# A change to a kernel

A Trainium2 kernel in raw Bass. Each change is traced through the code before it is run; then its result is given, and at the end why.

## The inputs

From the reference program:

~~~python
kernel_name = 'mk_conv_attn_hybrid_d2_conv_nchw256_r4_d4c63b'
~~~

The reference program's inputs, by name, type and shape:

~~~text
x: float32 [4, 64, 16, 16]
L0_conv_proj1_w: float32 [64, 64]
L0_conv_proj1_b: float32 [64]
L0_conv_conv0_w: float32 [64, 1, 5, 5]
L0_conv_conv0_b: float32 [64]
L0_conv_inproj_w: float32 [64, 64]
L0_conv_inproj_b: float32 [64]
L0_conv_dw_w: float32 [64, 1, 3, 3]
L0_conv_dw_b: float32 [64]
L0_conv_ln_g: float32 [64]
L0_conv_ln_b: float32 [64]
L0_conv_off_w: float32 [64, 144]
L0_conv_off_b: float32 [144]
L0_conv_mask_w: float32 [64, 72]
L0_conv_mask_b: float32 [72]
L0_conv_outproj_w: float32 [64, 64]
L0_conv_outproj_b: float32 [64]
L0_conv_conv_w: float32 [64, 64]
L0_conv_conv_b: float32 [64]
L0_conv_proj2_w: float32 [64, 64]
L0_conv_proj2_b: float32 [64]
L1_attn_att_w: float32 [192]
L1_attn_z_w: float32 [64, 128]
L1_attn_z_b: float32 [64]
L1_attn_r_w: float32 [64, 128]
L1_attn_r_b: float32 [64]
L1_attn_f_w: float32 [64, 128]
L1_attn_f_b: float32 [64]
L1_ffn_router_w: float32 [8, 64]
L1_ffn_w1: float32 [8, 64, 64]
L1_ffn_b1: float32 [8, 64]
L1_ffn_w2: float32 [8, 64, 64]
L1_ffn_b2: float32 [8, 64]
~~~

## The kernel

This version passes the check below. Parts that the changes do not touch are left out, as marked.

~~~python
import math
from contextlib import ExitStack
import concourse.bass as bass
from concourse import mybir
ALU = mybir.AluOpType
ACT = mybir.ActivationFunctionType
AX_X = mybir.AxisListType.X
F32 = mybir.dt.float32
BF16 = mybir.dt.bfloat16
I32 = mybir.dt.int32
P = 128
B, C, H, W = 4, 64, 16, 16
BL = 2
BH = B // BL
HW = H * W
N = BL * HW
IT = HW // P
G, GC, K3 = 8, 8, 3
NPT = K3 * K3
XL = 4
XQ = W // XL
XG = XL * G
VW = XL * C
OM = 3 * G * NPT
E = 8
EP = E // 2
# ... lines 27 to 33 left out
TILE = 32
TG = P // TILE
PE5, PE3 = 20, 9
AR = 3
POOLED = (3, 4)
# ... lines 39 to 45 stand in the diff
    ("proj1", P), ("w5", 25), ("w3", 9), ("b_proj1", 1), ("b_conv0", 1), ("b_dw", 1), ("g_ln", 1), ("b_ln", 1),
    ("eps", 1), ("one", 1), ("minus_one", 1), ("b_proj2", 1), ("b_outproj", 1), ("b_conv", 1), ("wb", 1), ("wc", 1),
    ("b_z", 1), ("b_r", 1), ("b_f", 1), ("b1", EP), ("later", 2), ("ident2", C),
    ("ident", P), ("wa", BH), ("center", P), ("mean", P),
# ... lines 50 to 55 left out
COL = {}
# ... lines 57 to 61 left out
CUTS = [0, COL["ident"][0], COL["inproj"][0], COL["outproj_t"][0], COL["w1"][0], NCOL]
def conv_attn_moe(nc, A_x, A_w, v_dram, out):
    ctx = ExitStack()
    with ctx:
        def sb(name, shape, dt=F32):
            return ctx.enter_context(nc.sbuf_tensor(name, shape, dt))
        def sem(name):
            return ctx.enter_context(nc.semaphore(name))
        wts = sb("wts", [P, NCOL])
        def w(name, a=0, b=None, p0=0, p1=P):
            at, width = COL[name]
            return wts[p0:p1, at + a:at + (width if b is None else b)]
        def half(bh):
            return bh * 64, bh * 64 + 64
# ... lines 76 to 78 left out
        ident4 = sb("ident4", [P, TILE])
        center4 = sb("center4", [P, 2, C])
        cenh = sb("cenh", [P, P])
        w_oc = sb("w_oc", [P, P])
# ... lines 83 to 95 stand in the diff
        h_dense = sb("h_dense", [P, BL, VWX, H, XQ])
        b_dwc = sb("b_dwc", [P, 1])
# ... lines 98 to 112 left out
        over_sum = sb("over_sum", [P, BL])
        far = sb("far", [1, BL], I32)
        ym = sb("ym", [P, BL, K3, NPT * XG])
        terms = sb("terms", [P, BL, K3, K3, NPT * XG])
# ... lines 117 to 140 left out
        def late(*shape, place="prod"):
            size = 1
            for n in shape:
                size *= n
            whole = (prod[:, :, :, :, :].rearrange("p b y x c -> p b (y x c)") if place == "prod"
                     else terms[:, :, :, :, :].rearrange("p b x y c -> p b (x y c)"))
            assert taken[place] + size <= whole.shape[2]
            flat = whole[:, :, taken[place]:taken[place] + size]
            taken[place] += size
            return flat if len(shape) == 1 else flat.rearrange("p b (a n) -> p b a n", a=shape[0])
        t0 = late(HW, place="terms")
        xh = late(HW, place="terms")
        q = late(HW, place="terms")
# ... lines 154 to 160 stand in the diff
        zt = late(HW)
        rt = late(HW)
        ft = late(HW)
        rx_ = late(HW)
        fz_ = late(HW)
        gsum = late(HW)
        sq2 = late(HW)
# ... lines 168 to 173 stand in the diff
        h_act = prod[:, :, :, :, :].rearrange("p b y x c -> p b (y x c)")[:, :, 0:EP * BH * HW].rearrange(
            "p b (e n) -> p b e n", e=EP)
        h_cmb = late(2, BH * HW)
# ... lines 177 to 184 left out
        NT = IT * BH
# ... lines 186 to 189 left out
        p1 = sb("p1", [P, BL, NT, E])
# ... lines 191 to 194 left out
        k2 = sb("k2", [P, BL, NT])
        p2 = sb("p2", [P, BL, NT, E])
        both = sb("both", [P, BL, NT, E])
        apart = sb("apart", [P, BL, NT, E])
        gap = sb("gap", [P, BL, NT])
# ... lines 200 to 209 stand in the diff
        x_loaded = sem("x_loaded")
        pads_zero = sem("pads_zero")
        zeros_set = sem("zeros_set")
        edges_cleared = sem("edges_cleared")
        ones_set = sem("ones_set")
        idle_set = sem("idle_set")
# ... lines 216 to 219 left out
        diag3_set = sem("diag3_set")
        cenh_set = sem("cenh_set")
# ... lines 222 to 227 stand in the diff
        acc5_step = sem("acc5_step")
        taps5_done = sem("taps5_done")
# ... lines 230 to 236 left out
        h_ready = sem("h_ready")
        h_copied = sem("h_copied")
# ... lines 239 to 244 stand in the diff
        sq1_done = sem("sq1_done")
        var1_done = sem("var1_done")
# ... lines 247 to 262 left out
        a5_copied = sem("a5_copied")
# ... lines 264 to 270 left out
        over_done = sem("over_done")
        over_total = sem("over_total")
        far_set = sem("far_set")
        a5_done = sem("a5_done")
        prod_done = sem("prod_done")
# ... lines 276 to 282 left out
        d2_done = sem("d2_done")
# ... lines 284 to 286 left out
        sq2_done = sem("sq2_done")
        var2_done = sem("var2_done")
        ln2_done = sem("ln2_done")
        rstd2_done = sem("rstd2_done")
        xh_done = sem("xh_done")
# ... lines 292 to 310 left out
        z_done = sem("z_done")
        f_done = sem("f_done")
# ... lines 313 to 319 stand in the diff
        ln3_done = sem("ln3_done")
        rstd3_done = sem("rstd3_done")
        x2_done = sem("x2_done")
        base_done = sem("base_done")
        route_done = sem("route_done")
        rsub_done = sem("rsub_done")
# ... lines 326 to 330 left out
        combT_copied = sem("combT_copied")
        hid_done = sem("hid_done")
        gelu_done = sem("gelu_done")
        spread_done = sem("spread_done")
        hcmb_done = sem("hcmb_done")
# ... lines 336 to 338 left out
        w_loaded = [sem(f"w_loaded{i}") for i in range(len(CUTS) - 1)]
# ... lines 340 to 360 left out
        def row_group(r):
            return r * TILE, r * TILE + TILE
# ... lines 363 to 370 left out
        def tap3_banks(bl, first, last):
            at = QB * (1 - bl)
# ... lines 373 to 379 left out
        def hid_out(bl, ep, bh):
            at = ep % 2 * HW
            return bank(bl, bh)[:, at:at + HW]
        def hid_in(bl, ep):
            at = ep % 2 * HW
            return ps[:, bl * QB:bl * QB + BH, at:at + HW]
# ... lines 386 to 392 stand in the diff
        def slab_pair(bl, half_):
            first = SLAB_BANKS[2 * half_]
            return ps[:, first:first + 2, bl * VW:(bl + 1) * VW]
# ... lines 396 to 407 left out
        def a5_rows(bl, first, last):
            i, at = (0, first) if first < AR else (1, first - AR)
# ... lines 410 to 413 left out
        def _(sp):
            sp.dma_start(x_in[:, :, :], A_x).then_inc(x_loaded, 16)
            for i in (1, 3):
                sp.dma_start(wts[:, CUTS[i]:CUTS[i + 1]], A_w[:, CUTS[i]:CUTS[i + 1]]).then_inc(w_loaded[i], 16)
            sp.wait_ge(zeros_set, 1)
            for dy in FETCHED:
                for bh in range(BH):
                    e0, e1 = edge_rows(bh, dy)
# ... lines 422 to 427 stand in the diff
                    for bh in range(BH):
                        d0, d1_ = inner_rows(bh, dy)
                        s0 = d0 + (dy - K5 // 2) * XQ
                        sp.dma_start(v_win[d0:d1_, bl, dy, :], v_tok[s0:s0 + d1_ - d0, bl, :]).then_inc(
                            (v_above if dy < K5 // 2 else v_below)[bl], 16)
            for bl in range(BL):
                for bh in range(BH):
                    p0, p1_ = half(bh)
                    inside = v_blocks[BL * bh + bl, :, 2:2 + H, :].rearrange("q y n -> y q n")
                    sp.dma_start(inside, v_tok[p0:p1_, bl, :]).then_inc(v_stored[bl], 16)
            for bl in range(BL):
                sp.wait_ge(v_stored[bl], 16 * BH)
# ... lines 440 to 444 left out
        def _(pool):
# ... lines 446 to 468 left out
            g.tensor_scalar(cenh[:, :], w("center"), 0.5, None, ALU.mult).then_inc(cenh_set, 1)
            g.tensor_scalar(xb[:, :, :], x_in[:, :, :], w("b_proj2"), None, ALU.add).then_inc(xb_ready, 1)
            pool.wait_ge(w_loaded[2], 16)
            left = w("b_row", p1=PARTS)
            for i in range(PARTS - 1):
# ... lines 474 to 477 left out
                g.tensor_scalar(b_row_rest[:, i, :], b_row_part[:, i, :], w("later", i, i + 1, 0, PARTS), None,
                                ALU.mult).then_inc(b_row_step, 1)
                pool.wait_ge(b_row_step, 3 * i + 2)
                g.tensor_tensor(b_row_rest[:, i, :], b_row_rest[:, i, :], left, ALU.add).then_inc(b_row_step, 1)
                left = b_row_rest[:, i, :]
# ... lines 483 to 490 stand in the diff
                    pool.wait_ge(b2_step, 2 * i)
                g.tensor_copy(b2_parts[:, i, :], left).then_inc(b2_step, 1)
                if i < PARTS - 1:
                    pool.wait_ge(b2_step, 2 * i + 1)
                    g.tensor_tensor(b2_rest[:, i, :], left, b2_parts[:, i, :], ALU.subtract).then_inc(b2_step, 1)
                    left = b2_rest[:, i, :]
            pool.wait_ge(ones_set, 4)
# ... lines 498 to 502 left out
            def products(bl, dy):
# ... lines 504 to 506 left out
                weights = a5_rows_sb[:, bl, dy - AR, :].rearrange("p (d x) -> p d x", d=K5)
                g.tensor_tensor(prod[:, bl, dy, :, :].rearrange("p d (x c) -> p d x c", c=GC), win,
                                weights.unsqueeze(3).broadcast_to([P, K5, XG, GC]),
                                ALU.mult).then_inc(pool_prod_done, 1)
            def near_terms(bl):
                pool.wait_ge(ym_done, K3 * (bl + 1))
                pool.wait_ge(near_x_done, bl + 1)
                g.tensor_tensor(terms[:, bl, 1, :, :], ym[:, bl, :, :],
                                near_hat[:, bl, :].unsqueeze(1).broadcast_to([P, K3, NPT * XG]),
                                ALU.mult).then_inc(near_term_done, 1)
            near_terms(0)
            near_terms(1)
            for bl in range(BL):
# ... lines 520 to 526 stand in the diff
                    pool.wait_ge(v_stored[bl], 16 * BH)
# ... lines 528 to 536 left out
                    def hats(dst, axis, coordinate):
                        at = wts[:, bass.ds(g0 + coordinate, 1)].broadcast_to([P, NPT * XG])
# ... lines 539 to 581 left out
            for bl in range(BL):
                pool.wait_ge(prinv_done, bl + 1)
                g.tensor_copy(inv_tok[:, bl, :, :, :], prinv[:, bl, :, :].unsqueeze(3).broadcast_to([P, IT, BH, C])
# ... lines 585 to 593 stand in the diff
            LN_EXP = "natural_log_exp_and_others"
            act.dma_start(wts[:, CUTS[0]:CUTS[1]], A_w[:, CUTS[0]:CUTS[1]]).then_inc(w_loaded[0], 16)
            for i in (2, 4):
                act.dma_start(wts[:, CUTS[i]:CUTS[i + 1]], A_w[:, CUTS[i]:CUTS[i + 1]]).then_inc(w_loaded[i], 16)
            a.preload_act_table(ACT.Gelu)
            act.wait_ge(w_loaded[0], 16)
            act.wait_ge(pads_zero, 1)
            for bl in range(BL):
                act.wait_ge(proj1_done, bl + 1)
                a.activation(upad[:, bl, 2:2 + H, 2:2 + W], grid(bank(bl, 0)[:, 0:HW]), ACT.Gelu,
                             bias=w("b_proj1")).then_inc(u_ready, 1)
            a.preload_act_table_set(LN_EXP)
# ... lines 606 to 619 stand in the diff
                             hpad[:, bl, 1:1 + H, 1:1 + W].rearrange("p y (q x) -> p x y q", x=XL), ACT.Copy).then_inc(h_copied, 1)
            for bl in range(BL):
                act.wait_ge(taps3_done, bl + 1)
                a.activation(by_tap3[:, bl, 0:TG // 2, :], tap3_banks(bl, 0, TG // 2), ACT.Copy).then_inc(out3_act, 1)
            def square(bl, src, dst, ready, done, bias=0.0):
                act.wait_ge(ready, bl + 1)
                a.activation(dst[:, bl, :], src, ACT.Square, bias=bias).then_inc(done, 1)
            def inverse_std(bl, log, dst, ready, between, done, src=None):
                act.wait_ge(ready, bl + 1)
                a.activation(log[:, bl, :], bank(bl, 1)[:, HW:2 * HW] if src is None else src, ACT.Ln,
                             bias=w("eps")).then_inc(between, 1)
                act.wait_ge(between, bl + 1)
                a.activation(dst[:, bl, :], log[:, bl, :], ACT.Exp, scale=-0.5).then_inc(done, 1)
# ... lines 633 to 682 left out
            def softmax_exp(bl):
                act.wait_ge(nbias_done, bl + 1)
                for bh in range(BH):
                    for it in range(IT):
                        a.activation(pr[:, bl, bh * IT + it, :], bank(bl, bh)[:, it * HW:(it + 1) * HW], ACT.Exp,
                                     bias=nbias[:, bl, it, bh:bh + 1],
                                     accum_out=prsum[:, bl, it, bh:bh + 1]).then_inc(exp_done, 1)
            def copy_turned(bl, bh):
                act.wait_ge(pT_done, BH * bl + bh + 1)
                a.activation(prT[:, bl, bh, :], bank(bl, bh), ACT.Copy).then_inc(pT_copied_act, 1)
            def copy_inverse(bl):
                act.wait_ge(inv_row_done, bl + 1)
                a.activation(inv_row[:, bl, :], bank(bl, 0)[:, 0:HW], ACT.Copy).then_inc(inv_row_copied, 1)
            def gates(bl):
                act.wait_ge(gates_done, 2 * bl + 1)
                a.activation(rt[:, bl, :], bank(bl, 3)[:, HW:2 * HW], ACT.Tanh, bias=half_rf[:, 0:1],
                             scale=0.5).then_inc(r_done, 1)
                a.activation(zt[:, bl, :], bank(bl, 3)[:, 0:HW], ACT.Tanh, bias=w("b_z")).then_inc(z_done, 1)
# ... lines 701 to 711 stand in the diff
            copy_a5(1)
            copy_slabs(0, 0)
# ... lines 714 to 723 stand in the diff
            softmax_exp(1)
# ... lines 725 to 746 left out
        def _(dve):
# ... lines 748 to 764 left out
            def add_taps(bl):
                dve.wait_ge(conv5_done, bl + 1)
                dve.wait_ge(acc5_step, (bl + 1) * (K5 * K5 - PE5))
                v.tensor_tensor(hpad[:, bl, 1:1 + H, 1:1 + W], grid(h_ps(bl)), grid(acc5[:, bl, :]),
                                ALU.add).then_inc(h_ready, 1)
# ... lines 770 to 778 left out
            for bl in range(BL):
                dve.wait_ge(taps3_done, bl + 1)
# ... lines 781 to 787 stand in the diff
            normed1(1)
            for bl in range(BL):
                dve.wait_ge(v_done, bl + 1)
                v.tensor_copy(v_tok[:, bl, :], bank(bl, 0)[:, 0:CELLS]).then_inc(v_copied, 1)
# ... lines 792 to 831 left out
            def products(bl, dy):
                if dy == K5 // 2:
                    dve.wait_ge(v_copied, bl + 1)
# ... lines 835 to 837 left out
                win = window(bl, dy)
# ... lines 839 to 847 stand in the diff
                v.tensor_tensor(samp[:, bl, :].rearrange("p (x c) -> p x c", c=GC),
                                close_ps(bl).rearrange("p (x c) -> p x c", c=GC),
                                rsum[:, bl, :].unsqueeze(2).broadcast_to([P, XG, GC]), ALU.mult).then_inc(samp_done, 1)
            def gate_u(bl):
                dve.wait_ge(attn0_done, bl + 1)
                dve.wait_ge(u_ready, bl + 1)
                dve.wait_ge(combos_copied, 1)
                v.scalar_tensor_tensor(out=grid(zu[:, bl, :]), in0=grid(bank(bl, 2)[:, 0:HW]), scalar=b_oc[:, 0:1],
                                       in1=upad[:, bl, 2:2 + H, 2:2 + W], op0=ALU.add,
                                       op1=ALU.mult).then_inc(zu_done, 1)
# ... lines 858 to 861 left out
            def normed2(bl):
                dve.wait_ge(rstd2_done, bl + 1)
                v.tensor_tensor(xh[:, bl, :], bank(bl, 1)[:, 0:HW], rstd2[:, bl, :], ALU.mult).then_inc(xh_done, 1)
                dve.wait_ge(xh_done, bl + 1)
                v.tensor_scalar(q[:, bl, :], xh[:, bl, :], w("wc"), w("wb"), ALU.mult, ALU.add).then_inc(q_done, 1)
# ... lines 867 to 891 left out
            def scale_att(bl):
                dve.wait_ge(att_done, bl + 1)
                dve.wait_ge(inv_row_copied, bl + 1)
                v.tensor_tensor(att[:, bl, :], bank(bl, 2)[:, HW:2 * HW], inv_row[:, bl, :],
                                ALU.mult).then_inc(att_scaled, 1)
            def gated(bl):
                dve.wait_ge(r_done, bl + 1)
                v.scalar_tensor_tensor(out=rx_[:, bl, :], in0=rt[:, bl, :], scalar=0.5, in1=xh[:, bl, :], op0=ALU.mult,
                                       op1=ALU.mult).then_inc(rx_done, 1)
                dve.wait_ge(rx_done, bl + 1)
                dve.wait_ge(t0h_done, bl + 1)
                v.tensor_tensor(gsum[:, bl, :], rx_[:, bl, :], t0h[:, bl, :], ALU.add).then_inc(gsum_done, 1)
                dve.wait_ge(z_done, bl + 1)
# ... lines 905 to 914 stand in the diff
            softmax(0)
# ... lines 916 to 923 left out
            for bl in range(BL):
# ... lines 925 to 932 stand in the diff
            inverse_sums(1)
# ... lines 934 to 937 left out
            gate_u(0)
# ... lines 939 to 946 stand in the diff
            copy_turned(0, 0)
# ... lines 948 to 956 left out
            def routed(build, *outside):
# ... lines 958 to 963 left out
                steps[0] += 1
# ... lines 965 to 971 stand in the diff
            rank = w("rank").unsqueeze(1).broadcast_to([P, NT, E])
            routed(lambda b: v.tensor_reduce(rmax[:, b, :], logits(b), AX_X, ALU.max), route_done)
            for bl in range(BL):
                dve.wait_ge(route_step[bl], 1)
                v.tensor_tensor(rsub[:, bl, :, :], logits(bl), over_e(rmax, bl), ALU.subtract).then_inc(rsub_done, 1)
# ... lines 977 to 1000 left out
            routed(lambda b: v.tensor_copy(cparts[:, b, :, 1, :], crest[:, b, :, :]))
            for bl in range(BL):
                dve.wait_ge(route_step[bl], steps[0])
                v.tensor_tensor(cparts[:, bl, :, 2, :], crest[:, bl, :, :], cparts[:, bl, :, 1, :],
                                ALU.subtract).then_inc(comb_done, 1)
# ... lines 1006 to 1012 stand in the diff
                dve.wait_ge(spread_done, n + 1)
                if n >= 4:
                    dve.wait_ge(y_done, n - 3)
                v.tensor_tensor(h_cmb[:, bl, ep % 2, :], h_act[:, bl, ep, :], spread_bank(n),
                                ALU.mult).then_inc(hcmb_done, 1)
            for bl in range(BL):
                dve.wait_ge(base_done, bl + 1)
                dve.wait_ge(y_done, 2 * EP - 2 + 2 * bl)
                v.tensor_tensor(res[:, bl, :], bank(bl, 3)[:, 0:HW], base_out[:, bl, :], ALU.add).then_inc(res_done, 1)
        @block.tensor
        def _(pe):
            def mm(out_, lhsT, rhs, start=True, stop=True):
                return nc.tensor.matmul(out_, lhsT, rhs, start=start, stop=stop, skip_group_check=True)
            def keep_warm(n, into):
                for _ in range(n):
                    mm(into, idle[:, 0:P], idle[:, :])
# ... lines 1029 to 1052 left out
            def conv3(bl):
                pe.wait_ge(h_ready, bl + 1)
                for first in range(0, PE3, TG):
                    for r in range(TG):
                        p0, p1_ = row_group(r)
# ... lines 1058 to 1062 left out
            def sum_taps3(bl):
# ... lines 1064 to 1066 left out
                for part in range(2):
                    for bh in range(BH):
                        o0, o1 = half(bh)
                        last = mm(d1_ps(bl)[o0:o1, :].rearrange("p (x n) -> p n x", x=XL), center4[:, part, :],
# ... lines 1071 to 1085 stand in the diff
            def values(bl):
                pe.wait_ge(h_copied, bl + 1)
                pe.wait_ge(halo_copied, 2 * bl + 2)
                for part, (e0, e1) in enumerate(((2, 2 + XL), (0, 2), (2 + XL, VWX))):
                    mm(bank(bl, 0)[:, e0 * C:e1 * C].rearrange("p (x c) -> p x c", c=C), ones[:, part, :],
                       b_row[:, 0:C].unsqueeze(1).broadcast_to([PARTS, e1 - e0, C]), part == 0, False)
                for e in range(VWX):
                    for bh in range(BH):
                        p0, p1_ = half(bh)
# ... lines 1095 to 1103 left out
            def offsets(bl):
                pe.wait_ge(x1_done, bl + 1)
                for kind in (2, 1, 0):
                    for xl in range(XL):
                        for bh in range(BH):
                            p0, p1_ = half(bh)
                            into = om_ps(bl, kind).rearrange("p (q x g) -> p q x g", x=XL, g=G)[p0:p1_, :, xl, :]
                            last = mm(into, tokens(x1, bl, bh, xl),
                                      w("offmask", kind * NPT * G, (kind + 1) * NPT * G, p0, p1_), False, True)
                    if kind == 2:
                        last.then_inc(mask_done, 1)
                last.then_inc(off_done, 1)
# ... lines 1116 to 1126 stand in the diff
            sum_taps3(1)
            pe.wait_ge(w_loaded[2], 16)
            pe.wait_ge(ones_set, 4)
            pe.wait_ge(b_row_step, 3 * PARTS - 2)
# ... lines 1131 to 1141 left out
            def window_weights(bl):
# ... lines 1143 to 1147 left out
                for jx in order:
# ... lines 1149 to 1152 left out
                    for jy in range(K3):
# ... lines 1154 to 1158 left out
                        if jy:
                            last = mm(a5_rows(bl, AR, AR + jy)[:, :, jx:jx + K3, :], unit, term[:, cut:K3],
# ... lines 1161 to 1170 stand in the diff
                    pe.wait_ge(pool_prod_done, len(POOLED) + POOLED.index(dy) + 1)
                else:
                    pe.wait_ge(prod_done, PRODUCT_ORDER.index((1, dy)) + 1)
                for dx in range(K5):
                    n = at * K5 + dx
                    o0, o1 = row_group(n % TG)
                    for r in range(TG):
                        p0, p1_ = row_group(r)
# ... lines 1179 to 1188 left out
            def sum_slabs(bl):
                pe.wait_ge(a5_copied, BL)
                pe.wait_ge(slabs_act, bl + 1)
                pe.wait_ge(slabs_dve, bl + 1)
                for r in range(TG):
                    o0, o1 = row_group(r)
                    last = mm(close_ps(bl)[o0:o1, :], ident4[:, :], by_slab[:, bl, r, :])
# ... lines 1196 to 1202 stand in the diff
                pe.wait_ge(slow_done, bl + 1)
                for xl in range(XL):
                    for bh in range(BH):
                        p0, p1_ = half(bh)
                        last = mm(turned_ps(bl)[p0:p1_, xl * 64:xl * 64 + 64], samp[p0:p1_, bl, xl * C:(xl + 1) * C],
                                  w("ident2", p0=p0, p1=p1_))
                last.then_inc(sT_done, 1)
            def project(bl):
                pe.wait_ge(sT_copied, bl + 1)
                mm(bank(bl, 2)[:, 0:HW], w_oc[:, :], samp_t[:, bl, :]).then_inc(attn0_done, 1)
# ... lines 1213 to 1218 stand in the diff
                mm(bank(bl, 1)[:, HW:2 * HW], w("mean"), tile[:, bl, :]).then_inc(done, 1)
            def scores(bl, it):
                if it == 0:
                    pe.wait_ge(q_done, bl + 1)
                    pe.wait_ge(t0_copied, bl + 1)
                for m in range(2):
                    for bh in range(BH):
                        p0, p1_ = half(bh)
                        o0, o1 = half(m)
                        c0 = it * P + m * 64
# ... lines 1229 to 1254 left out
            def attend(bl):
# ... lines 1256 to 1258 left out
                for jt in range(IT):
                    for bh in range(BH):
                        p0, p1_ = half(bh)
# ... lines 1262 to 1269 stand in the diff
                pe.wait_ge(nbias_done, bl + 1)
# ... lines 1271 to 1276 left out
            def centre3(bl):
# ... lines 1278 to 1313 stand in the diff
            turn(1, 0)
# ... lines 1315 to 1318 left out
            forget_x(1)
# ... lines 1320 to 1331 stand in the diff
                for it in range(IT):
                    at = NT * E + it * BH
                    last = mm(bank(bl, 2)[:, at:at + BH], rstd3[:, bl, it * P:(it + 1) * P], w("ident")[:, 0:P:C])
                last.then_inc(rstd_turned, 1)
            def hidden(pair, bl):
# ... lines 1337 to 1340 left out
                for ep in (2 * pair, 2 * pair + 1):
                    for bh in range(BH):
                        p0, p1_ = half(bh)
                        at = (ep * BH + bh) * P
                        last = mm(hid_out(bl, ep, bh), w("w1", at, at + P, p0, p1_), x2[p0:p1_, bl, :])
# ... lines 1346 to 1376 stand in the diff
                for bh in range(BH):
                    p0, p1_ = half(bh)
                    last = mm(bank(bl, 3)[p0:p1_, 0:HW], w("w2", ep * C, (ep + 1) * C),
                              h_cmb[:, bl, ep % 2, bh * HW:(bh + 1) * HW], False, ep == EP - 1)
# ... lines 1381 to 1387 stand in the diff
            for bl in range(BL):
                turn_rstd(bl)
            hidden(0, 0)
            hidden(0, 1)
# ... lines 1392 to 1412 stand in the diff
    import numpy as np
# ... lines 1414 to 1468 left out
    for bh in range(BH):
# ... lines 1470 to 1474 left out
    pick = np.zeros((P, EP, 2, C), np.float32)
# ... lines 1476 to 1506 left out
~~~

## The check

Each version is built for the chip and then run in the instruction-level simulator with its race detector on. The run must end, and the outputs must be finite and agree with the reference within bounds. A version can fail by a data race, a semaphore race, a deadlock, NaN or inf, wrong values, a read of memory that it has not written, or a refusal by the build. The simulator fills memory that was never written with NaN and refuses most reads of bytes that still belong to an earlier tile.

## Change 1, to the kernel above

~~~diff
--- before.py
+++ after.py
@@ -39,7 +39,7 @@
 VECTOR_ROWS = (2, 0, 1)
 PRODUCT_ORDER = tuple((bl, dy) for bl in range(BL) for dy in VECTOR_ROWS)
 FETCHED = (3, 0, 4, 1)
-WARM = {"projection": 8, "conv5": 2, "weights": 3, "close_l0": 2, "route": 4}
+WARM = {"projection": 8, "conv5": 2,  "route": 4}
 QB = 4
 PARTS = 3
 FIELDS = [
@@ -83,13 +83,14 @@
         b_oc = sb("b_oc", [P, 1])
         w2c = sb("w2c", [P, P])
         half_rf = sb("half_rf", [P, 2])
-        pick_b = sb("pick_b", [PARTS * E, EP * P], BF16)
+        pick_b = sb("pick_b", [2 * TILE, EP * P], BF16)
         ident_b = sb("ident_b", [P, P], BF16)
         b_row = sb("b_row", [PARTS, C + OM], BF16)
         b_row_rest = sb("b_row_rest", [PARTS, 2, C + OM])
         b_row_part = sb("b_row_part", [PARTS, 2, C + OM], BF16)
         b2_parts = sb("b2_parts", [PARTS * E, PARTS, C], BF16)
         b2_rest = sb("b2_rest", [PARTS * E, 2, C])
+        b2_stack = sb("b2_stack", [PARTS * TILE, C], BF16)
         upad = sb("upad", [P, BL, UP, UP])
         acc5 = sb("acc5", [P, BL, HW])
         hpad = sb("hpad", [P, BL, HP, HP])
@@ -154,7 +155,6 @@
         t0h = late(HW, place="terms")
         base_out = late(HW, place="terms")
         xh_tok = late(IT, P, place="terms")
-        t2 = late(HW, place="terms")
         pr = late(BH * IT, HW)
         prT = late(BH, IT * HW)
         att = late(HW)
@@ -168,6 +168,7 @@
         lnv2 = late(HW)
         rstd2 = late(HW)
         sq3 = late(HW)
+        fz_half = late(HW, place="terms")
         lnv3 = late(HW, place="terms")
         rstd3 = late(HW, place="terms")
         x2 = late(HW, place="terms")
@@ -200,10 +201,11 @@
         lead = sb("lead", [P, BL, NT])
         tilt = sb("tilt", [P, BL, NT, E])
         router_c = sb("router_c", [P, BH * E])
+        router_h = sb("router_h", [P, BH * E])
         comb = sb("comb", [P, BL, NT, E])
         crest = sb("crest", [P, BL, NT, E])
-        cparts = sb("cparts", [P, BL, NT, PARTS, E], BF16)
-        comb_t = sb("comb_t", [PARTS * E, BL, BH * HW], BF16)
+        cparts = sb("cparts", [P, BL, NT, TILE // E, E], BF16)
+        comb_t = sb("comb_t", [PARTS * TILE, BL, BH * HW], BF16)
         ps = ctx.enter_context(nc.psum_tensor("ps", [P, BL * QB, 512], F32))
         def bank(bl, i):
             return ps[:, bl * QB + i, :]
@@ -222,6 +224,8 @@
         half_set = sem("half_set")
         pick_set = sem("pick_set")
         b2_step = sem("b2_step")
+        pads_cleared = sem("pads_cleared")
+        experts_copied = sem("experts_copied")
         b_row_step = sem("b_row_step")
         proj1_done = sem("proj1_done")
         u_ready = sem("u_ready")
@@ -239,6 +243,8 @@
         halo_copied = sem("halo_copied")
         combos_done = sem("combos_done")
         combos_copied = sem("combos_copied")
+        dw_bias_done = sem("dw_bias_done")
+        dw_bias_copied = sem("dw_bias_copied")
         d1_done = sem("d1_done")
         v_done = sem("v_done")
         v_copied = sem("v_copied")
@@ -313,7 +319,7 @@
         rx_done = sem("rx_done")
         fz_done = sem("fz_done")
         gsum_done = sem("gsum_done")
-        t2_done = sem("t2_done")
+        base_step = sem("base_step")
         d3_done = sem("d3_done")
         sq3_done = sem("sq3_done")
         var3_done = sem("var3_done")
@@ -386,7 +392,7 @@
         def expert(n):
             return n // 4 * 2 + n % 2, n // 2 % BL
         def spread_bank(n):
-            return bank(n % 2, 2) if n // 2 != 2 else bank(0, n % 2)
+            return bank(n % 2, 2) if n // 2 % 2 == 0 else bank(0, n % 2)
         SLAB_BANKS = (2, 3, 6, 7)
         def slab_out(r):
             return ps[:, SLAB_BANKS[r], :].rearrange("p (b n) -> p b n", b=BL)
@@ -422,6 +428,12 @@
                     sp.dma_start(v_win[e0:e1, :, dy, :], zeros[0:e1 - e0, :].rearrange("p (b n) -> p b n", b=BL)
                                  ).then_inc(edges_cleared, 16)
             sp.wait_ge(edges_cleared, len(FETCHED) * BH * 16)
+            sp.wait_ge(pick_set, 1)
+            sp.dma_start(pick_b[TILE:TILE + PARTS * E, :], pick_b[0:PARTS * E, :]).then_inc(experts_copied, 16)
+            sp.wait_ge(pads_cleared, 1)
+            sp.wait_ge(b2_step, 2 * PARTS - 1)
+            for i in range(PARTS):
+                sp.dma_start(b2_stack[i * TILE:i * TILE + PARTS * E, :], b2_parts[:, i, :]).then_inc(experts_copied, 16)
             for bl in range(BL):
                 sp.wait_ge(v_copied, bl + 1)
                 for dy in FETCHED:
@@ -483,8 +495,10 @@
             pool.wait_ge(b_row_step, 3 * PARTS - 3)
             g.tensor_copy(b_row[:, :], left).then_inc(b_row_step, 1)
             pool.wait_ge(w_loaded[4], 16)
-            g.tensor_copy(pick_b[:, :], w("pick", p1=PARTS * E)).then_inc(pick_set, 1)
+            g.tensor_copy(pick_b[0:PARTS * E, :], w("pick", p1=PARTS * E)).then_inc(pick_set, 1)
             g.tensor_copy(ident_b[:, :], w("ident")).then_inc(pick_set, 1)
+            g.memset(b2_stack[:, :], 0.0).then_inc(pads_cleared, 1)
+            g.memset(cparts[:, :, :, PARTS, :], 0.0).then_inc(pads_cleared, 1)
             left = w("b2", p1=PARTS * E)
             for i in range(PARTS):
                 if i:
@@ -520,7 +534,7 @@
                 for dy in POOLED:
                     products(bl, dy)
             for bl in range(BL):
-                pool.wait_ge(far_set, bl + 1)
+                pool.wait_ge(far_set, 1)
                 is_far = pool.value_load(far[0:1, bl:bl + 1], min_val=0, max_val=1)
                 with pool.If(is_far > 0):
                     pool.wait_ge(samp_done, bl + 1)
@@ -585,9 +599,14 @@
                               ).then_inc(inv_tok_set, 1)
             for bl in range(BL):
                 pool.wait_ge(x2_done, bl + 1)
-                pool.wait_ge(t2_done, bl + 1)
+                pool.wait_ge(gsum_done, bl + 1)
+                pool.wait_ge(fz_done, bl + 1)
                 pool.wait_ge(combT_copied, BL)
-                g.tensor_tensor(base_out[:, bl, :], t2[:, bl, :], x2[:, bl, :], ALU.add).then_inc(base_done, 1)
+                g.tensor_tensor(base_out[:, bl, :], gsum[:, bl, :], x2[:, bl, :], ALU.add).then_inc(base_step, 1)
+                g.tensor_scalar(fz_half[:, bl, :], fz_[:, bl, :], 0.5, None, ALU.mult).then_inc(base_step, 1)
+                pool.wait_ge(base_step, 2 * bl + 2)
+                g.tensor_tensor(base_out[:, bl, :], base_out[:, bl, :], fz_half[:, bl, :],
+                                ALU.add).then_inc(base_done, 1)
         @block.scalar
         def _(act):
             a = nc.scalar
@@ -606,14 +625,8 @@
             act.wait_ge(taps5_done, 1)
             for bl in range(BL):
                 a.activation(by_tap5[:, bl, 0:TG // 2, :], tap5_banks(bl, 0, TG // 2), ACT.Copy).then_inc(out5_act, 1)
-            act.wait_ge(combos_done, 1)
-            act.wait_ge(w_loaded[1], 16)
-            act.wait_ge(ones_set, 4)
-            a.activation(w_oc[:, :], bank(1, 2)[:, HW:HW + P], ACT.Copy)
-            a.activation(b_oc[:, :], bank(1, 2)[:, HW + P:HW + P + 1], ACT.Identity, bias=w("b_conv"))
-            a.activation(b_dwc[:, :], bank(1, 2)[:, HW + P + 1:HW + P + 2], ACT.Copy)
-            a.activation(router_c[:, :], bank(1, 3)[:, HW + P:HW + P + BH * E], ACT.Copy)
-            a.activation(w2c[:, :], bank(1, 3)[:, HW:HW + P], ACT.Copy).then_inc(combos_copied, 1)
+            act.wait_ge(dw_bias_done, 1)
+            a.activation(b_dwc[:, :], bank(1, 2)[:, HW:HW + 1], ACT.Copy).then_inc(dw_bias_copied, 1)
             for bl in range(BL):
                 act.wait_ge(h_ready, bl + 1)
                 a.activation(h_dense[:, bl, 2:2 + XL, :, :],
@@ -701,11 +714,20 @@
                 act.wait_ge(gates_done, 2 * bl + 2)
                 a.activation(ft[:, bl, :], bank(bl, 2)[:, 0:HW], ACT.Tanh, bias=half_rf[:, 1:2],
                              scale=0.5).then_inc(f_done, 1)
+            def copy_combos():
+                act.wait_ge(combos_done, 1)
+                a.activation(w_oc[:, :], bank(1, 0)[:, 0:P], ACT.Copy)
+                a.activation(w2c[:, :], bank(1, 0)[:, P:2 * P], ACT.Copy)
+                a.activation(b_oc[:, :], bank(1, 0)[:, 2 * P:2 * P + 1], ACT.Identity, bias=w("b_conv"))
+                routed = bank(1, 0)[:, 2 * P + 1:2 * P + 1 + BH * E]
+                a.activation(router_c[:, :], routed, ACT.Copy)
+                a.activation(router_h[:, :], routed, ACT.Copy, scale=0.5).then_inc(combos_copied, 1)
             mask_exp(0)
             near_x(0)
             near_x(1)
             abs_y(1)
             mask_exp(1)
+            copy_combos()
             over(0)
             over(1)
             copy_a5(0)
@@ -714,10 +736,10 @@
             copy_slabs(1, 0)
             samples(0)
             samples(1)
-            square(0, bank(0, 1)[:, 0:HW], sq2, d2_done, sq2_done)
-            inverse_std(0, lnv2, rstd2, var2_done, ln2_done, rstd2_done)
-            square(1, bank(1, 1)[:, 0:HW], sq2, d2_done, sq2_done)
-            inverse_std(1, lnv2, rstd2, var2_done, ln2_done, rstd2_done)
+            for bl in range(BL):
+                square(bl, bank(bl, 1)[:, 0:HW], sq2, d2_done, sq2_done)
+            for bl in range(BL):
+                inverse_std(bl, lnv2, rstd2, var2_done, ln2_done, rstd2_done)
             a.preload_act_table_set("exp_and_others")
             copy_tokens(0)
             softmax_exp(0)
@@ -781,7 +803,7 @@
                 v.tensor_copy(by_tap3[:, bl, TG // 2:TG, :], tap3_banks(bl, TG // 2, TG)).then_inc(out3_dve, 1)
             def normed1(bl):
                 dve.wait_ge(rstd1_done, bl + 1)
-                dve.wait_ge(combos_copied, 1)
+                dve.wait_ge(dw_bias_copied, 1)
                 v.scalar_tensor_tensor(out=xn[:, bl, :], in0=d1_ps(bl), scalar=b_dwc[:, 0:1], in1=rstd[:, bl, :],
                                        op0=ALU.add, op1=ALU.mult).then_inc(xn_done, 1)
             normed1(0)
@@ -839,9 +861,9 @@
                 v.tensor_tensor(prod[:, bl, dy, :, :].rearrange("p d (x c) -> p d x c", c=GC), win,
                                 a5_rows(bl, dy, dy + 1)[:, 0].unsqueeze(3).broadcast_to([P, K5, XG, GC]),
                                 ALU.mult).then_inc(prod_done, 1)
-            def flags(bl):
-                dve.wait_ge(over_total, bl + 1)
-                v.tensor_scalar(far[:, bl:bl + 1], bank(bl, 1)[0:1, 511:512], 0.0, None, ALU.is_gt).then_inc(far_set, 1)
+            def flags():
+                dve.wait_ge(over_total, 1)
+                v.tensor_scalar(far[:, :], bank(0, 0)[0:1, 512 - BL:512], 0.0, None, ALU.is_gt).then_inc(far_set, 1)
             def normalise(bl):
                 dve.wait_ge(sum_done, bl + 1)
                 dve.wait_ge(rsum_done, bl + 1)
@@ -905,10 +927,6 @@
                 dve.wait_ge(f_done, bl + 1)
                 v.scalar_tensor_tensor(out=fz_[:, bl, :], in0=ft[:, bl, :], scalar=1.0, in1=zt[:, bl, :], op0=ALU.add,
                                        op1=ALU.mult).then_inc(fz_done, 1)
-                dve.wait_ge(fz_done, bl + 1)
-                dve.wait_ge(gsum_done, bl + 1)
-                v.scalar_tensor_tensor(out=t2[:, bl, :], in0=fz_[:, bl, :], scalar=0.5, in1=gsum[:, bl, :],
-                                       op0=ALU.mult, op1=ALU.add).then_inc(t2_done, 1)
             def normed3(bl):
                 dve.wait_ge(rstd3_done, bl + 1)
                 v.tensor_tensor(x2[:, bl, :], bank(bl, 0)[:, 0:HW], rstd3[:, bl, :], ALU.mult).then_inc(x2_done, 1)
@@ -925,8 +943,7 @@
                 for dy in VECTOR_ROWS:
                     products(bl, dy)
                     if bl and dy == VECTOR_ROWS[0]:
-                        flags(0)
-                        flags(1)
+                        flags()
             mask_sums(0)
             mask_sums(1)
             inverse_sums(0)
@@ -939,8 +956,8 @@
             gate_u(1)
             copy_t0(0)
             normed2(0)
+            normed2(1)
             copy_t0(1)
-            normed2(1)
             score_max(0)
             t0_xh(0)
             score_max(1)
@@ -965,7 +982,7 @@
             def over_e(t, bl):
                 return t[:, bl, :].unsqueeze(2).broadcast_to([P, NT, E])
             def logits(bl):
-                return bank(bl, 2)[:, 0:NT * E].rearrange("p (t e) -> p t e", e=E)
+                return bank(bl, 3)[:, 0:NT * E].rearrange("p (t e) -> p t e", e=E)
             def rstd_tok(bl):
                 return bank(bl, 2)[:, NT * E:NT * E + NT]
             steps = [0]
@@ -1006,7 +1023,7 @@
             for bl in range(BL):
                 dve.wait_ge(combT_done, bl + 1)
                 v.tensor_copy(comb_t[:, bl, :],
-                              bank(bl, 2).bitcast(BF16)[0:PARTS * E, 0:BH * HW]).then_inc(combT_copied, 1)
+                              bank(bl, 2).bitcast(BF16)[0:PARTS * TILE, 0:BH * HW]).then_inc(combT_copied, 1)
             for n in range(EP * BL):
                 ep, bl = expert(n)
                 dve.wait_ge(gelu_done, n + 1)
@@ -1071,15 +1088,17 @@
                                   by_tap3[:, bl, 2 * bh + part, :].rearrange("p (n x) -> p n x", x=XL),
                                   part == 0, part == 1)
                 last.then_inc(d1_done, 1)
+            def dw_bias():
+                pe.wait_ge(w_loaded[1], 16)
+                mm(bank(1, 2)[:, HW:HW + 1], w("center"), w("b_dw")).then_inc(dw_bias_done, 1)
             def combos():
-                pe.wait_ge(w_loaded[1], 16)
                 pe.wait_ge(w_loaded[3], 16)
-                mm(bank(1, 2)[:, HW:HW + P], w("outproj_t"), w("conv"))
-                mm(bank(1, 2)[:, HW + P:HW + P + 1], w("conv"), w("b_outproj"))
-                mm(bank(1, 2)[:, HW + P + 1:HW + P + 2], w("center"), w("b_dw"))
                 pe.wait_ge(w_loaded[4], 16)
-                mm(bank(1, 3)[:, HW + P:HW + P + BH * E], w("center"), w("router"))
-                mm(bank(1, 3)[:, HW:HW + P], w("proj2_t"), w("center")).then_inc(combos_done, 1)
+                pe.wait_ge(v_copied, BL)
+                mm(bank(1, 0)[:, 0:P], w("outproj_t"), w("conv"))
+                mm(bank(1, 0)[:, P:2 * P], w("proj2_t"), w("center"))
+                mm(bank(1, 0)[:, 2 * P:2 * P + 1], w("conv"), w("b_outproj"))
+                mm(bank(1, 0)[:, 2 * P + 1:2 * P + 1 + BH * E], w("center"), w("router")).then_inc(combos_done, 1)
             def variance1(bl):
                 pe.wait_ge(sq1_done, bl + 1)
                 mm(var1_ps(bl), w("mean"), sq[:, bl, :]).then_inc(var1_done, 1)
@@ -1116,11 +1135,11 @@
             pe.wait_ge(diag5_set, 1)
             pe.wait_ge(u_ready, 2)
             conv5()
-            combos()
+            dw_bias()
             sum_taps5(0)
             sum_taps5(1)
             pe.wait_ge(diag3_set, 1)
-            pe.wait_ge(combos_copied, 1)
+            pe.wait_ge(dw_bias_copied, 1)
             conv3(0)
             conv3(1)
             sum_taps3(0)
@@ -1161,10 +1180,10 @@
                                       jx == order[0] and jy == 1,
                                       jx == order[-1] and jy == K3 - 1)
                 last.then_inc(a5_done, 1)
-            def flags(bl):
-                pe.wait_ge(over_done, bl + 1)
-                pe.wait_ge(a5_copied, BL)
-                mm(bank(bl, 1)[0:1, 511:512], over_sum[:, bl:bl + 1], w("one")).then_inc(over_total, 1)
+            def flags():
+                pe.wait_ge(over_done, BL)
+                pe.wait_ge(prod_done, len(VECTOR_ROWS))
+                mm(bank(0, 0)[0:1, 512 - BL:512], w("one"), over_sum[:, :]).then_inc(over_total, 1)
             def slab_tiles(at):
                 dy = ROWS[at]
                 if dy in POOLED:
@@ -1196,7 +1215,7 @@
                 last.then_inc(sum_done, 1)
             def shortcut(bl):
                 pe.wait_ge(xb_ready, 1)
-                pe.wait_ge(far_set, BL)
+                pe.wait_ge(a5_copied, bl + 1)
                 mm(bank(bl, 1)[:, 0:HW], w("center"), xb[:, bl, :], True, False)
             def to_channels(bl):
                 pe.wait_ge(samp_done, bl + 1)
@@ -1213,6 +1232,7 @@
             def close_l0(bl):
                 pe.wait_ge(zu_done, bl + 1)
                 mm(bank(bl, 1)[:, 0:HW], w2c[:, :], zu[:, bl, :], False, True).then_inc(d2_done, 1)
+            def outer(bl):
                 mm(bank(bl, 2)[:, 0:HW], w("proj2"), zu[:, bl, :]).then_inc(t0_done, 1)
             def variance(bl, tile, ready, done):
                 pe.wait_ge(ready, bl + 1)
@@ -1262,8 +1282,10 @@
                         last = mm(bank(bl, 2)[p0:p1_, HW:2 * HW], xh_tok[:, bl, jt, p0:p1_],
                                   prT[:, bl, bh, jt * HW:(jt + 1) * HW], False, jt == IT - 1)
                 last.then_inc(att_done, 1)
-            def gates_x(bl):
+            def reset_x(bl):
+                pe.wait_ge(xh_done, bl + 1)
                 mm(bank(bl, 3)[:, HW:2 * HW], w("rx"), xh[:, bl, :], True, False)
+            def update_x(bl):
                 mm(bank(bl, 3)[:, 0:HW], w("zx"), xh[:, bl, :], False, False)
             def forget_x(bl):
                 pe.wait_ge(xtok_copied, bl + 1)
@@ -1278,36 +1300,40 @@
                 pe.wait_ge(cenh_set, 1)
                 pe.wait_ge(gsum_done, bl + 1)
                 mm(bank(bl, 0)[:, 0:HW], w("center"), gsum[:, bl, :], True, False)
+                route(bl, gsum, router_c, True)
                 pe.wait_ge(fz_done, bl + 1)
                 mm(bank(bl, 0)[:, 0:HW], cenh[:, :], fz_[:, bl, :], False, True).then_inc(d3_done, 1)
-            pe.wait_ge(v_copied, BL)
-            keep_warm(WARM["weights"], bank(1, 0))
+                route(bl, fz_, router_h, False).then_inc(route_done, 1)
+            combos()
             window_weights(0)
+            pe.wait_ge(combos_copied, 1)
             window_weights(1)
-            flags(0)
-            flags(1)
+            shortcut(0)
+            flags()
+            shortcut(1)
             window_sum()
-            shortcut(0)
             sum_slabs(0)
             sum_slabs(1)
             to_channels(0)
-            shortcut(1)
+            to_channels(1)
             project(0)
-            to_channels(1)
+            project(1)
             close_l0(0)
-            project(1)
+            close_l0(1)
             variance(0, sq2, sq2_done, var2_done)
-            keep_warm(WARM["close_l0"], bank(0, 0))
-            close_l0(1)
+            outer(0)
             variance(1, sq2, sq2_done, var2_done)
+            outer(1)
+            reset_x(0)
             scores(0, 0)
             scores(0, 1)
             token_major(0)
+            update_x(0)
             scores(1, 0)
             scores(1, 1)
             token_major(1)
-            for bl in range(BL):
-                gates_x(bl)
+            reset_x(1)
+            update_x(1)
             turn(0, 0)
             forget_x(0)
             turn(0, 1)
@@ -1320,12 +1346,12 @@
             attend(1)
             for bl in range(BL):
                 gates(bl)
-            def route(bl):
-                pe.wait_ge(t2_done, bl + 1)
+            def route(bl, part, weights, first):
+                pe.wait_ge(z_done, bl + 1)
                 for it in range(IT):
-                    last = mm(bank(bl, 2)[:, it * BH * E:(it + 1) * BH * E], t2[:, bl, it * P:(it + 1) * P],
-                              router_c[:, :])
-                last.then_inc(route_done, 1)
+                    last = mm(bank(bl, 3)[:, it * BH * E:(it + 1) * BH * E], part[:, bl, it * P:(it + 1) * P],
+                              weights[:, :], first and it == 0, not first)
+                return last
             def turn_rstd(bl):
                 pe.wait_ge(rstd3_done, bl + 1)
                 pe.wait_ge(rsub_done, bl + 1)
@@ -1346,31 +1372,36 @@
                 last.then_inc(hid_done, 1)
             def turn_comb(bl):
                 pe.wait_ge(pick_set, 2)
+                pe.wait_ge(pads_cleared, 2)
                 pe.wait_ge(comb_done, bl + 1)
                 turned = bank(bl, 2).bitcast(BF16)
                 for bh in range(BH):
                     for it in range(IT):
                         c0 = bh * HW + it * P
-                        last = nc.tensor.transpose(
-                            turned[0:PARTS * E, c0:c0 + P],
-                            cparts[:, bl, it * BH + bh, :, :].rearrange("p a e -> p (a e)"), ident_b[:, :])
+                        for r in range(PARTS):
+                            o0, o1 = row_group(r)
+                            last = nc.tensor.transpose(
+                                turned[o0:o1, c0:c0 + P],
+                                cparts[:, bl, it * BH + bh, :, :].rearrange("p a e -> p (a e)"), ident_b[:, :])
                 last.then_inc(combT_done, 1)
             def bias2(bl):
-                pe.wait_ge(b2_step, 2 * PARTS - 1)
-                for i in range(PARTS):
-                    for bh in range(BH):
-                        p0, p1_ = half(bh)
-                        mm(bank(bl, 3)[p0:p1_, 0:HW], b2_parts[:, i, :], comb_t[:, bl, bh * HW:(bh + 1) * HW],
-                           i == 0, False)
-            def spread(n):
-                ep, bl = expert(n)
-                if n < 2:
-                    pe.wait_ge(combT_copied, n + 1)
-                elif n // 2 == 2:
+                pe.wait_ge(experts_copied, 16 * (PARTS + 1))
+                pe.wait_ge(combT_copied, bl + 1)
+                for bh in range(BH):
+                    p0, p1_ = half(bh)
+                    mm(bank(bl, 3)[p0:p1_, 0:HW], b2_stack[:, :], comb_t[:, bl, bh * HW:(bh + 1) * HW], True, False)
+            def spread_pair(first):
+                if first == 2:
                     pe.wait_ge(gelu_done, 6)
-                else:
-                    pe.wait_ge(hcmb_done, (n - 1, n - 3)[n // 6])
-                mm(spread_bank(n), pick_b[:, ep * P:(ep + 1) * P], comb_t[:, bl, :]).then_inc(spread_done, 1)
+                elif first > 2:
+                    pe.wait_ge(hcmb_done, first - 2)
+                for n in (first, first + 1):
+                    if first == 0:
+                        pe.wait_ge(combT_copied, n + 1)
+                    ep, bl = expert(n)
+                    at = n % 2 * TILE
+                    mm(spread_bank(n), pick_b[at:at + PARTS * E, ep * P:(ep + 1) * P],
+                       comb_t[at:at + PARTS * E, bl, :]).then_inc(spread_done, 1)
             def second(n):
                 ep, bl = expert(n)
                 pe.wait_ge(hcmb_done, n + 1)
@@ -1381,7 +1412,6 @@
                 last.then_inc(y_done, 1)
             for bl in range(BL):
                 centre3(bl)
-                route(bl)
             for bl in range(BL):
                 variance(bl, sq3, sq3_done, var3_done)
             keep_warm(WARM["route"], bank(0, 3))
@@ -1392,21 +1422,17 @@
             for bl in range(BL):
                 turn_comb(bl)
             hidden(1, 0)
-            spread(0)
-            spread(1)
+            spread_pair(0)
+            for bl in range(BL):
+                bias2(bl)
             hidden(1, 1)
-            for bl in range(BL):
-                bias2(bl)
-            spread(2)
+            spread_pair(2)
             second(0)
-            spread(3)
             second(1)
-            spread(4)
-            spread(5)
+            spread_pair(4)
             second(2)
             second(3)
-            spread(6)
-            spread(7)
+            spread_pair(6)
             for n in range(4, 2 * EP):
                 second(n)
 def _packed(i):
~~~

### Trace

1. The diff, hunk by hunk.
   - WARM loses "weights" and "close_l0" and keeps "route": 4.
   - pick_b grows to 64 partitions; b2_stack [96, C] is new.
   - t2 goes; fz_half enters the "terms" place.
   - router_h is new; cparts gets 4 parts; comb_t gets 96 partitions.
   - Semaphores pads_cleared, experts_copied, dw_bias_done, dw_bias_copied and base_step are added; t2_done goes.
   - spread_bank alternates by pair.
   - SP gets four copies; Pool gets two memsets, one far_set wait and a three-step base_out.
   - ACT copies the b_dw combination early and the rest in copy_combos; squares precede both inverse_std calls.
   - DVE: flags becomes one call on bank(0,0), t2 goes, normed2(1) moves up, and logits move to bank(bl,3).
   - PE: dw_bias, combos in bank(1,0), flags, shortcut, outer, reset_x/update_x, route inside centre3, three transposes per block, stacked bias2 and spread_pair.

2. Space. t2 and fz_half are both HW wide in terms and take the same offset after xh_tok. b2_stack adds 128 bytes per partition, router_h 64, and cparts 128. Growth is small.

3. dw_bias writes bank(1,2)[:, 256:257]. ACT waits dw_bias_done, copies, and increments dw_bias_copied; PE waits for that before conv3, and normed1 waits for it too. b_dwc has a writer before its reader. This closes.

4. combos: columns 0:128, 128:256, 256 and 257:273 of bank(1,0). Is v still being read there? `pe.wait_ge(v_copied, BL)` says both v copies are finished. The next writer, window_weights(1), stands behind `pe.wait_ge(combos_copied, 1)`. b_conv lies before "ident", so it is in cut 0, for which ACT waited. Each group has its own columns and a single matmul, so clearing bits of the bank loses nothing.

5. flags: lhsT w("one") [P,1], rhs over_sum [P,2], output [1,2] at columns 510:512 of bank(0,0). AR*K5*XG = 480 columns hold the weights, so 510 is beyond them. `pe.wait_ge(prod_done, 3)` covers DVE's three products of bl 0. DVE runs product (1,2), then flags(), which waits over_total 1. Could PE wait on DVE in a circle? PE needs over_done 2 from ACT and prod_done 3, both reached without flags. far_set 1 then covers both columns, so Pool's wait of 1 for either bl suffices.

6. shortcut(bl) waits a5_copied bl+1 before overwriting bank(bl,1). The old flag column has left that bank, so far_set is not needed there. close_l0 still precedes variance in the bank. ACT's square(1) waits d2_done 2, which PE reaches through close_l0(1) before variance(0): no circle. DVE's normed2(1) needs variance(1), which PE issues without needing copy_t0(1).

7. token_major's lines are left out, but the old gates_x had no copy wait of its own, and on PE forget_x alone waits xtok_copied; nothing printed places token_major in bank 3.

8. base_out: gsum + x2, then fz_half = 0.5*fz_. The wait is base_step 2 for bl 0 and 4 for bl 1, after which the sum is taken. The value equals the old t2 + x2.

9. route arithmetic: for bl 0, gsum with first True writes bank(0,3) columns 0:16 with start and 16:32 without, on bits just cleared, so both overwrite. The fz_ part has start False and adds at 0:16 and 16:32. z_done 1 shows ACT has read both tanh inputs of bank(0,3), since rt comes before zt on ACT. The logits are complete at route_done 1.

10. What touches bank(0,3) next? The PE tail reads: centre3(0), centre3(1), variance(0), variance(1), then `keep_warm(WARM["route"], bank(0, 3))`. That line stays, and WARM["route"] is still 4. keep_warm issues `mm(into, idle[:, 0:P], idle[:, :])` with default start=True, into the whole of bank(0,3), four times, with no wait of its own. Before the change the logits lay in bank(bl,2), so bank 3 was free. Now `logits(bl)` is `bank(bl, 3)[:, 0:NT * E]`, columns 0:32.

11. Does something hold PE back until DVE has read logits(0)? DVE's first read is the rmax reduce, released by route_done, and a second is `logits(bl)` in rsub, which increments rsub_done. PE waits rsub_done only in turn_rstd, after keep_warm. The waits before it are in centre3 (cenh_set, gsum_done, fz_done, z_done) and variance (sq3_done). So the four writes and DVE's reads of the same bytes are unordered. The Trainium skill's PSUM page calls for PSUM access by two engines to be guarded by bank and quadrant; this pair is not. Depending on timing, the router values are also replaced by idle's product.

12. Transposes: cparts blocks are [128, 32], giving outputs at partitions 0:32, 32:64 and 64:96. Pad part 3 is memset, and PE waits pads_cleared 2. b2_stack is zeroed before SP's copies by pads_cleared 1, and its rows 24:32 of each group stay zero. bias2 contracts 96 rows and waits experts_copied 64 = 4 DMAs of 16. The sum is right.

13. spread_pair(0), n = 1: at = 32, so it reads pick_b[32:56], written only by the SP copy that increments experts_copied. The sole wait on experts_copied is in bias2, which PE issues after spread_pair(0). `pick_set` 2 covers Pool's source rows only. In time the copy is issued much earlier.

14. Spread banks: pair 2,3 goes to bank(0,0) and bank(0,1) after gelu_done 6; pair 4,5 to bank(0,2) and bank(1,2) after hcmb_done 2; pair 6,7 to bank(0,0) and bank(0,1) after hcmb_done 4. The two row tiles of each pair write different banks. DVE's y_done n-3 for n = 4 needs second(0), issued before. No cycle appears.

15. Ranking. Step 11 is met first: PE fills bank(0,3) right after the variances while DVE reads the logits there, unordered on any schedule. Step 13 comes later. Wrong router values could follow, but the race detector should report first.

Verdict before the run: it fails with a data race (chance of passing: 3 in 100).

### Result

The version failed with a data race.

~~~text
PsumBankConflict: PSUM bank conflict (core 0): PE WRITE(ps) and the earlier DVE READ(ps) both use PSUM bank 3, partitions 0-31, and nothing orders them: the earlier instruction is DVE instruction #88 and engine PE is only synchronized with DVE instructions through #85.
Prior Instruction I-788 : DVE TensorTensor wait:S[route_step0]>=1 out=[dt.float32@rsub_set:[[64, 128], [1, 32]]] in=[dt.float32@ps_set+1536:[[4096, 128], [1, 32]], dt.float32@rmax_set:[[8, 128], [1, 4], [0, 8]]] op=AluOpType.subtract  update:S[rsub_done]++1
Current Instruction I-1546 :  PE Matmult out=[dt.float32@ps_set+1536:[[4096, 128], [1, 512]]] in=[dt.bfloat16@idle_set:[[512, 128], [1, 512]], dt.bfloat16@idle_set:[[512, 128], [1, 128]]] start_tensor_calc=True stop_tensor_calc=True tile_size=(128, 128) tile_position=(0, 0) 
~~~

## Trying a fix

Steps 10 and 11 found this: I-1546 is the `keep_warm` matmul into bank 3, I-788 (DVE #88) the `rsub` read; PE knows DVE through #85. The warm-up needs a free bank, `bank(0, 2)`. An `experts_copied` wait before the first spread is added also.

~~~diff
--- before.py
+++ after.py
@@ -1392,5 +1392,7 @@
                     mm(bank(bl, 3)[p0:p1_, 0:HW], b2_stack[:, :], comb_t[:, bl, bh * HW:(bh + 1) * HW], True, False)
             def spread_pair(first):
-                if first == 2:
+                if first == 0:
+                    pe.wait_ge(experts_copied, 16 * (PARTS + 1))
+                elif first == 2:
                     pe.wait_ge(gelu_done, 6)
                 elif first > 2:
@@ -1415,5 +1417,5 @@
             for bl in range(BL):
                 variance(bl, sq3, sq3_done, var3_done)
-            keep_warm(WARM["route"], bank(0, 3))
+            keep_warm(WARM["route"], bank(0, 2))
             for bl in range(BL):
                 turn_rstd(bl)
~~~

By `fz_done` the attention and forget sums in `bank(0, 2)` have been read, and its next contents come from `turn_rstd`, later on PE. The logits in bank 3 stay whole until `bias2`, behind `combT_copied`. All four SP copies, 64 counts, now precede the first `spread_pair`; SP needs nothing from the tail for them, so no cycle appears. The stacked transposes and row-tiled spreads have not yet run and remain the main risk. Chance of passing: 85 in 100.

The patched version passed the check.

The pass confirms that the warm-up in `bank(0, 2)` meets no reported conflict; no chip ran it. The patch cures the fault without a new wait there. "The warm-up needs a free bank" is too strong: a wait for `rsub_done` before it would also do. That the attention sums were read by `fz_done` rests on left-out calls. The added wait holds `spread_pair(0)` for all four copies, though it reads one, and is not proven alone.

## Why change 1 failed

The deciding rule, from the message and the Trainium skill's PSUM page, is that two engines' accesses need ordering per bank and quadrant. In the first kernel the warm-up was safe because the logits lay in bank 2. A chip could be harmed, by a collision or by logits replaced before they are read. Chip behaviour is not run.

The trace in hindsight. The forecast was right. Steps 10 and 11 decided it. Step 7 leaned on left-out lines for token_major. The patched version passed with token_major unchanged, so no conflict in bank 3 was reported from it. Step 13's pair, the SP copy into `pick_b[TILE:TILE + PARTS * E, :]` against `spread_pair(0)`, was never reported by a run; the patched version has a wait for `experts_copied` before the first spread. No message shows a need for that wait.

To carry over. When a change moves live data to another PSUM bank, look for unchanged writers of that bank, such as warm-up matmuls with no wait of their own, and check that the last reader is waited for before them, or move those writers to a bank whose contents have been read.
